# A change to a kernel

A Trainium2 kernel in raw Bass. Each change is traced through the code before it is run; then its result is given, and at the end why.

## The inputs

From the reference program:

~~~python
kernel_name = 'mk_flamingo_gated_d4_seqx_r4_9e7516'
~~~

The reference program's inputs, by name, type and shape:

~~~text
x: float32 [8, 112, 1024]
ctx_4096: float32 [8, 375, 1024]
g_xattn: float32 [4]
g_ffn: float32 [4]
L0_xattn_Wq: float32 [1536, 1024]
L0_xattn_Wk: float32 [384, 1024]
L0_xattn_Wv: float32 [384, 1024]
L0_xattn_Wo: float32 [1024, 1536]
L0_ffn_qweight: int8 [1024, 1024]
L0_ffn_wparams: float32 [1024]
L0_ffn_bias: float32 [1024]
L1_xattn_Wq: float32 [1024, 1024]
L1_xattn_bq: float32 [1024]
L1_xattn_Wk: float32 [1024, 1024]
L1_xattn_bk: float32 [1024]
L1_ffn_Wq: float32 [64, 1024]
L1_ffn_Wr: float32 [48, 64]
L1_ffn_aux_keys: float32 [256, 64]
L1_ffn_aux_values: float32 [256, 1024]
L1_ffn_Wvd: float32 [64, 1024]
L1_ffn_Wvu: float32 [1024, 64]
L1_ffn_Wu1: float32 [256, 1024]
L1_ffn_bu1: float32 [256]
L1_ffn_Wu2: float32 [1, 256]
L1_ffn_bu2: float32 [1]
L1_ffn_gate_w1: float32 []
L1_ffn_gate_bias: float32 []
L1_ffn_log_rel: float32 [256]
L2_xattn_Wq: float32 [1024, 1024]
L2_xattn_Wk: float32 [1024, 256]
L2_xattn_Wv: float32 [1024, 256]
L2_xattn_Wo: float32 [1024, 1024]
L2_ffn_w_gate_up: float32 [8192, 1024]
L2_ffn_w_down: float32 [1024, 4096]
L3_xattn_affine_w: float32 [16]
L3_xattn_affine_b: float32 [1]
L3_ffn_gate_w: float32 [8, 1024]
L3_ffn_lora_A: float32 [8, 64, 1024]
L3_ffn_lora_B: float32 [8, 1024, 64]
~~~

## The kernel

This version passes the check below. Parts that the changes do not touch are left out, as marked.

~~~python
from contextlib import ExitStack
import concourse.bass as bass
from concourse import mybir
F32 = mybir.dt.float32
BF16 = mybir.dt.bfloat16
FP8 = mybir.dt.float8e4
I8 = mybir.dt.int8
U32 = mybir.dt.uint32
ALU = mybir.AluOpType
ACT = mybir.ActivationFunctionType
AX = mybir.AxisListType.X
B, Q, D = 8, 112, 1024
CTX = 375
P = 128
KC = D // P
PAIRS = B // 2
# ... lines 17 to 24 left out
        self.full = [ctx.enter_context(nc.semaphore(f"bank_full{k}")) for k in range(8)]
        self.free = [ctx.enter_context(nc.semaphore(f"bank_free{k}")) for k in range(8)]
        self.used = [0] * 8
class Turns:
    def __init__(self, banks, order, rounds):
        self.banks, self.at, self.per = banks, {}, [0] * 8
        for name, k in order:
            self.at[name] = (k, self.per[k])
            self.per[k] += 1
        self.start = list(banks.used)
        for k in range(8):
            banks.used[k] += rounds * self.per[k]
    def tile(self, name):
        return self.banks.tile[self.at[name][0]]
    def full(self, name):
        return self.banks.full[self.at[name][0]]
    def free(self, name):
        return self.banks.free[self.at[name][0]]
    def count(self, name, turn):
        k, n = self.at[name]
        return turn * self.per[k] + (self.start[k] + n + 1)
class Scope:
# ... lines 47 to 50 left out
    def sb(self, name, shape, dt=F32):
        return self.ctx.enter_context(self.nc.sbuf_tensor(f"{self.stage}_{name}", shape, dt))
    def sem(self, name):
        self.sems.append(self.nc.alloc_semaphore(f"{self.stage}_{name}"))
        return self.sems[-1]
# ... lines 56 to 74 left out
class GatherBuffers:
    def __init__(self, nc, ctx, numbers, A):
        self.numbers, self.A = numbers, A
        self.whole = ctx.enter_context(nc.sbuf_tensor("gather_whole", [P, 16, 4096], FP8))
        flat = self.whole[:].rearrange("p u n -> p (u n)")
        self.spread = flat[:, 0:32768].bitcast(BF16).rearrange("p (c n) -> p c n", c=4)
# ... lines 81 to 95 left out
        self.identb = s.sb("identb", [P, P], BF16)
# ... lines 97 to 101 left out
def setup(nc, C, banks, g_xattn, g_ffn, masks):
    with ExitStack() as ctx:
# ... lines 104 to 120 left out
        def _(pe):
            for k in range(8):
                pe.sem_inc(banks.free[k], 1)
def stream_x(sp, x, x_in, x_out, x_loaded, x_done, x_stored):
    for s in range(2):
        sp.dma_start(x[:, s, :], x_in[s]).then_inc(x_loaded[s], 16)
    def store(b, p, s):
        sp.wait_ge(x_done, b + 1)
        sp.dma_start(x_out[b], x[:, s, :]).then_inc(x_stored[s], 16)
        sp.wait_ge(x_stored[s], p * 16 + 16)
# ... lines 131 to 140 left out
def stream_ahead(sp, x, z, x_in, x_out, x_loaded, z_loaded, x_done, x_stored, z_used, at_last):
    for s in range(2):
        sp.dma_start(x[:, s, :], x_in[s]).then_inc(x_loaded[s], 16)
    def pair(p, last):
# ... lines 145 to 150 left out
        for s in range(2):
            sp.wait_ge(x_done, p * 2 + (s + 1))
            sp.dma_start(x_out[p * 2 + s], x[:, s, :]).then_inc(x_stored[s], 16)
            sp.wait_ge(x_stored[s], p * 16 + 16)
# ... lines 155 to 186 left out
class Nearest:
# ... lines 188 to 197 left out
    def credits(self, dve):
        dve.sem_inc(self.xy_free, self.slots)
        dve.sem_inc(self.sq_free, len(self.work))
        dve.sem_inc(self.rank_stored, 16)
# ... lines 202 to 206 left out
    def begin(self, dve, b, slot, turn):
        dve.wait_ge(self.xy_loaded[slot], turn * 32 + 32)
# ... lines 209 to 217 left out
    def sort(self, dve, b, slot, i, k):
# ... lines 219 to 234 left out
        if i == n - 1:
            dve.sem_inc(self.xy_free, 1)
            dve.sem_inc(self.rank_ready, 1)
    def store(self, eng, b):
        t0, n = self.tiles[0], len(self.tiles)
        eng.wait_ge(self.rank_ready, b + 1)
        eng.dma_start(self.ranks[b][:, t0:t0 + n, :].rearrange("p t k -> p (t k)"), self.rank[:].rearrange("p t a k -> p (t a k)"))\
           .then_inc(self.rank_stored, 16)
# ... lines 243 to 253 left out
def quantised_ffn(nc, C, banks, gate, x_in, x_out, qweightT, wparams, bias, ahead):
# ... lines 255 to 257 left out
    with ExitStack() as ctx:
        s_ = Scope(nc, ctx, "qffn")
# ... lines 260 to 272 left out
        q_ready, qT_ready, bias_added, x_done, x_stored = (
            s_.sem(n) for n in ("q_ready", "qT_ready", "bias_added", "x_done", "x_stored"))
# ... lines 275 to 278 left out
        def _(sp):
# ... lines 280 to 289 left out
            for b in range(B):
                sp.wait_ge(x_done, b + 1)
                sp.dma_start(x_out[b], x[:, b, :]).then_inc(x_stored, 16)
                if b == 1:
                    sp.wait_ge(x_stored, 32)
                    ahead.load(sp, "z")
            sp.wait_ge(x_stored, 16 * B)
        @block.vector
        def _(dve):
# ... lines 299 to 326 left out
            def finished(b):
                dve.wait_ge(bias_added, b + 1)
                for n in range(2):
                    t = ("y", b, n)
                    dve.wait_ge(turns.full(t), turns.count(t, 0))
                    dve.scalar_tensor_tensor(out=turns.tile(t)[0:Q, :], in0=turns.tile(t)[0:Q, :], scalar=ascale[:, b, :],
                                             in1=wp[:, n * 512:(n + 1) * 512], op0=ALU.mult, op1=ALU.mult)
                dve.drain()
                for n in range(2):
                    t = ("y", b, n)
                    c = slice(n * 512, (n + 1) * 512)
                    op = dve.tensor_tensor(x[:, b, c], turns.tile(t)[0:Q, :], x[:, b, c], ALU.add)
                    op.then_inc(turns.free(t), 1)
                dve.drain().then_inc(x_done, 1)
# ... lines 341 to 376 left out
        def _(act):
# ... lines 378 to 383 left out
            def cast(i):
                act.copy(w[:, i * KP:(i + 1) * KP, :], w8[:, i * KP:(i + 1) * KP, :]).then_inc(w_cast, 1)
# ... lines 386 to 393 left out
            for b in range(B):
# ... lines 395 to 403 left out
                act.copy(qT[:, b % 2, :, :], o[:, 0:KC * Q].rearrange("p (k q) -> p k q", k=KC)).then_inc(turns.free(t), 1)
# ... lines 405 to 415 left out
def turn_rows(pe, C, turns, src, name, s, p, n=2):
# ... lines 417 to 423 left out
def copy_turned(act, turns, dst, name, s, p, ready, n=2):
# ... lines 425 to 438 left out
def plain_attention(nc, C, banks, gate, x_in, x_out, A, nearest, early, ahead):
    SCALE = float(D) ** -0.5
    with ExitStack() as ctx:
        s_ = Scope(nc, ctx, "plain")
# ... lines 443 to 455 left out
        x_stored = [s_.sem(f"x_stored{i}") for i in range(2)]
# ... lines 457 to 534 left out
        def _(act):
# ... lines 536 to 538 left out
            def pair(p, last):
# ... lines 540 to 570 left out
                points.store(act, p * 2 + 1)
                if not last:
# ... lines 573 to 577 left out
        def _(dve):
            for s in range(2):
                dve.sem_inc(ctx_free[s], 1)
            points.credits(dve)
            norm.in_place(dve, z, z_loaded, 0, z_ready)
            def pair(p, last):
# ... lines 584 to 607 left out
                if not last:
                    norm.in_place(dve, z, z_loaded, p + 1, z_ready)
                for s in range(2):
                    dve.wait_ge(x_loaded[s], p * 16 + 16)
                    for h in range(2):
                        t = ("o", s, h)
                        c = slice(h * 512, (h + 1) * 512)
# ... lines 615 to 620 left out
def memory_ffn(nc, C, banks, gate, x_in, x_out, A, early, ahead):
    BOT, RDIM, NSLOT, HU = 64, 48, 256, 256
    TAU_LOW, TAU_HIGH, EARLY_EXIT = 0.5, 2.0, 0.05
    with ExitStack() as ctx:
        s_ = Scope(nc, ctx, "mem")
# ... lines 626 to 653 left out
        max_ready, w_ready, wT_ready, v_ready, x_done, x_stored = (
            s_.sem(n) for n in ("max_ready", "w_ready", "wT_ready", "v_ready", "x_done", "x_stored"))
        order = [(("zT", 0, s, h), h) for s in range(2) for h in range(2)] + [(("query", 0), 2), (("hid", 0), 3), ("rk", 4), ("av", 5)]
        order += [("lsum", 6), (("rq", 0), 2)]
        for p in range(PAIRS):
            order += [(("scores", p, 0), 6), (("scores", p, 1), 7), (("learned", p), 3)]
            if p + 1 < PAIRS:
                order += [(("zT", p + 1, s, h), h) for s in range(2) for h in range(2)] + [(("query", p + 1), 2), (("hid", p + 1), 3)]
            order += [(("wT", p, 0), 4), (("wT", p, 1), 5), (("v", p), 7)]
            if p + 1 < PAIRS:
                order.append((("rq", p + 1), 2))
            order += [(("o", p, s, h), (4, 5, 0, 1)[2 * s + h]) for s in range(2) for h in range(2)]
        turns = Turns(banks, order, 1)
# ... lines 667 to 673 left out
        def _(sp):
# ... lines 675 to 678 left out
            for dst, src in tables:
                sp.dma_start(dst[:], src).then_inc(table_loaded, 16)
# ... lines 681 to 684 left out
            for b in range(B):
                sp.wait_ge(x_done, b + 1)
                sp.dma_start(x_out[b], x[b]).then_inc(x_stored, 16)
            sp.wait_ge(x_stored, 16 * B)
        @block.gpsimd
        def _(pool):
            for dst, src in small:
                pool.dma_start(dst[:], src).then_inc(small_loaded, 16)
        @block.tensor
        def _(pe):
            def turned(p):
                for s in range(2):
                    pe.wait_ge(z_ready, p * 2 + (s + 1))
                    zs = z[:, 2 * (p % 2) + s]
                    for h in range(2):
                        t = ("zT", p, s, h)
                        pe.wait_ge(turns.free(t), turns.count(t, 0))
                        for k in range(4):
                            c = (4 * h + k) * P
                            mm = pe.transpose(turns.tile(t)[:, k * Q:(k + 1) * Q], zs[:, c:c + P], C.ident[0:Q, 0:Q])
                        mm.then_inc(turns.full(t), 1)
# ... lines 706 to 784 left out
            turned(0)
# ... lines 786 to 790 left out
            for p in range(PAIRS):
                more = p + 1 < PAIRS
                scores(p)
                if more:
                    turned(p + 1)
# ... lines 796 to 805 left out
        def _(act):
            def turned(p):
                if p > 0:
                    act.wait_ge(turns.full(("hid", p - 1)), turns.count(("hid", p - 1), 0))
                for s in range(2):
                    for h in range(2):
                        t = ("zT", p, s, h)
                        act.wait_ge(turns.full(t), turns.count(t, 0))
                        act.activation(zT[:, 4 * h:4 * h + 4, s * Q:(s + 1) * Q], turns.tile(t)[:, 0:4 * Q].rearrange("p (k q) -> p k q", k=4),
                                       ACT.Copy).then_inc(turns.free(t), 1)
                    act.drain().then_inc(zT_ready, 1)
# ... lines 817 to 834 left out
            for dst, src in projections:
                act.dma_start(dst[:], src).then_inc(proj_loaded, 16)
            act.wait_ge(var_ready, 1)
            act.activation(std[:, 0:2], std[:, 0:2], ACT.Sqrt).then_inc(std_ready, 1)
            turned(0)
# ... lines 840 to 855 left out
            for p in range(PAIRS):
                more = p + 1 < PAIRS
                if more:
                    turned(p + 1)
# ... lines 860 to 878 left out
        def _(dve):
# ... lines 880 to 886 left out
            def variances(first, last):
                dve.drain()
                dve.tensor_scalar(std[:, first:last], mv[:, first:last, 1], EPS, None, ALU.add).then_inc(var_ready, 1)
            def coefficients(first, last, n):
                r = slice(first, last)
# ... lines 892 to 961 left out
            for p in range(PAIRS):
# ... lines 963 to 981 left out
                if p + 2 < PAIRS:
# ... lines 983 to 993 left out
                for s in range(2):
                    b = 2 * p + s
                    for h in range(2):
                        t = ("o", p, s, h)
                        c = slice(h * 512, (h + 1) * 512)
# ... lines 999 to 1003 left out
def latent_attention(nc, C, banks, gate, x_in, x_out, A, nearest):
    H, KV, HD = 16, 4, 96
    G = H // KV
    S = CTX + Q
# ... lines 1008 to 1011 left out
    with ExitStack() as ctx:
        s_ = Scope(nc, ctx, "latent")
# ... lines 1014 to 1016 left out
        hT = s_.sb("hT", [P, KC, S])
# ... lines 1018 to 1028 left out
        x_stored = [s_.sem(f"x_stored{i}") for i in range(2)]
# ... lines 1030 to 1032 left out
        max_ready, exp_ready, sum_ready, probs_ready, pT_ready, half_done, oT_ready, y_ready, x_done = (
            s_.sem(n) for n in ("max_ready", "exp_ready", "sum_ready", "probs_ready", "pT_ready", "half_done", "oT_ready",
# ... lines 1035 to 1039 left out
        turns = Turns(banks, order, B)
        block = ctx.enter_context(nc.Block())
        def every(eng, sequence):
            with eng.Fori(0, PAIRS - 1) as p:
                for s in range(2):
                    sequence(p, s, False)
            for s in range(2):
                sequence(PAIRS - 1, s, s == 1)
        @block.sync
        def _(sp):
            def load_x(b, s):
                sp.dma_start(x[:, s, :], x_in[b]).then_inc(x_loaded[s], 16)
            def load_rest(b):
                sp.wait_ge(hT_free, b + 1)
                sp.dma_start(hT[:, :, 0:CTX], A["ctxT"][b].rearrange("(k p) n -> p k n", p=P)).then_inc(ctx_loaded, 16)
# ... lines 1055 to 1059 left out
            def sequence(p, s, last):
                b = p * 2 + s
                if not last:
                    load_rest(b + 1)
                sp.wait_ge(x_done, b + 1)
                sp.dma_start(x_out[b], x[:, s, :]).then_inc(x_stored[s], 16)
                sp.wait_ge(x_stored[s], p * 16 + 16)
                if not isinstance(p, int):
                    load_x(b + 2, s)
            every(sp, sequence)
            points.stored(sp)
        @block.gpsimd
        def _(pool):
            pool.sem_inc(y_free, 1)
# ... lines 1074 to 1077 left out
            with pool.Fori(0, PAIRS) as p:
                for s in range(2):
                    for h in range(H):
                        pool.wait_ge(sum_ready, (p * 2 + s) * H + (h + 1))
                        pool.sem_inc(passed, 1)
# ... lines 1083 to 1087 left out
                    pool.sem_inc(y_free, 1)
        @block.tensor
        def _(pe):
# ... lines 1091 to 1096 left out
            def sequence(b):
# ... lines 1098 to 1100 left out
                for i in range(CTILES):
                    fill(("v", i), b, lambda k: hT[:, k, i * CT:(i + 1) * CT], lambda k: wv[:, k, :], CT, DK, KC)
                pe.wait_ge(zT_ready, b + 1)
                fill(("v", 3), b, lambda k: hT[:, k, CTX:S], lambda k: wv[:, k, :], Q, DK, KC)
                pe.wait_ge(wk_loaded, 16)
                for i in range(3):
                    fill(("k", i), b, lambda k: wk[:, k, i * P:(i + 1) * P], lambda k: hT[:, k, :], P, S, KC)
                pe.wait_ge(wq_loaded, 16)
                def queries(i):
                    t = ("qT", i)
                    pe.wait_ge(turns.free(t), turns.count(t, b))
                    for c in range(3):
                        for k in range(KC):
                            mm = pe.matmul(turns.tile(t)[:, c * Q:(c + 1) * Q], wq[:, k, (3 * i + c) * P:(3 * i + c + 1) * P],
                                           hT[:, k, CTX:S], start=(k == 0), stop=(k == KC - 1))
# ... lines 1116 to 1119 left out
                def outputs(i):
# ... lines 1121 to 1128 left out
                    mm.then_inc(turns.full(t) if half else half_done, 1)
# ... lines 1130 to 1166 left out
            with pe.Fori(0, B) as b:
                sequence(b)
        @block.scalar
        def _(act):
# ... lines 1171 to 1173 left out
            def sequence(p, s, last):
                b = p * 2 + s
                def empty(t, dst, src, scale=1.0):
                    act.wait_ge(turns.full(t), turns.count(t, b))
                    act.activation(dst, src, ACT.Copy, scale=scale).then_inc(turns.free(t), 1)
                copy_turned(act, turns, hT[:, :, CTX:S], "zT", 0, b, zT_ready)
# ... lines 1180 to 1194 left out
                def queries(i):
# ... lines 1196 to 1204 left out
                    if i == 3:
                        act.sem_inc(hT_free, 1)
# ... lines 1207 to 1229 left out
                points.store(act, b)
                outputs(KV - 2)
                if not last:
# ... lines 1233 to 1235 left out
                if not last:
# ... lines 1237 to 1241 left out
            every(act, sequence)
        @block.vector
        def _(dve):
            dve.sem_inc(hT_free, 1)
            points.credits(dve)
            def begun(b, slot, turn):
                dve.wait_ge(x_loaded[slot], turn * 16 + 16)
# ... lines 1249 to 1254 left out
            def sequence(p, s, last):
                b = p * 2 + s
                for i in range(2, 5):
                    points.sort(dve, b, 0, i, (5 * s + i) % 2)
                for step in range(H + 3):
                    h = step
                    if h < H:
                        t = ("S", h)
                        dve.wait_ge(turns.full(t), turns.count(t, b))
                        dve.tensor_reduce(nmax[:, h:h + 1], turns.tile(t)[0:Q, 0:S], AX, ALU.max, negate=True)\
                           .then_inc(max_ready, 1)
                    h = step - 1
                    if 0 <= h < H:
                        dve.wait_ge(exp_ready, b * H + (h + 1))
                        dve.reciprocal(rsum[:, h:h + 1], rsum[:, h:h + 1]).then_inc(sum_ready, 1)
                    h = step - 3
                    if h >= 0:
                        i = h // 2
                        t = ("pT", h)
                        dve.wait_ge(turns.full(t), turns.count(t, b))
                        if h % 2 == 0 and i >= 2:
                            if i % 2 == 0:
                                dve.wait_ge(half_done, b * KV + (i // 2))
                            else:
                                dve.wait_ge(turns.full(("o", i // 2 - 1)), turns.count(("o", i // 2 - 1), b))
                        dve.tensor_copy(pT[0:CT, i % 2, 0:3, h % 2, :], turns.tile(t)[0:CT, 0:3 * Q].rearrange("p (k q) -> p k q", k=3))
                        dve.tensor_copy(pT[0:Q, i % 2, 3, h % 2, :], turns.tile(t)[0:Q, 3 * Q:4 * Q]).then_inc(turns.free(t), 1)
                        dve.drain().then_inc(pT_ready, 1)
                if not last:
                    begun(b + 1, 1 - s, p + s)
            every(dve, sequence)
def grouped_attention(nc, C, banks, gate, x_in, x_out, A, wall, scales, codes, early, nearest, numbers, spare):
    HD, QUADS = 32, 8
# ... lines 1288 to 1292 left out
    PLAN = [([("k0", 0, 4)], ["w0"], [("k0", 4, 6)], [("k0", 6, 8), "w1", "o"]),
# ... lines 1294 to 1300 left out
    with ExitStack() as ctx:
        s_ = Scope(nc, ctx, "grouped")
# ... lines 1303 to 1324 left out
        x_stored = [s_.sem(f"x_stored{i}") for i in range(2)]
# ... lines 1326 to 1354 left out
        for g in range(BEGIN, END):
            first, middle, ahead, last = PLAN[g % QUADS]
            def uses(items):
                for item in items:
# ... lines 1359 to 1363 left out
                    elif t[0] == "qT":
                        order.extend([(("qT", t[1], i), 6 + i) for i in range(2)])
                    elif t[0] == "o":
# ... lines 1367 to 1373 left out
            uses(first)
# ... lines 1375 to 1380 left out
            uses(last)
        turns = Turns(banks, order, 1)
# ... lines 1383 to 1386 left out
        def _(sp):
# ... lines 1388 to 1405 left out
            for b in range(-1, B + 1):
# ... lines 1407 to 1419 left out
                if b >= 1:
                    sp.wait_ge(x_done, b)
                    sp.dma_start(x_out[b - 1], x[:, (b - 1) % 2, :]).then_inc(x_stored[(b - 1) % 2], 16)
                    if b + 1 < B:
                        sp.wait_ge(x_stored[(b - 1) % 2], (b - 1) // 2 * 16 + 16)
# ... lines 1425 to 1440 left out
            for i in range(2):
                sp.wait_ge(x_stored[i], 16 * PAIRS)
                sp.wait_ge(code_stored[i], 32 * 3 * PAIRS)
        @block.tensor
        def _(pe):
# ... lines 1446 to 1454 left out
            def do(items, g):
                for item in items:
# ... lines 1457 to 1462 left out
                    elif kind == "w":
# ... lines 1464 to 1466 left out
                        for k in range(KC):
                            mm = pe.transpose(o[:, k * P:(k + 1) * P], rounded[:, i % 2, k * P:(k + 1) * P], C.identb[:])
                        mm.then_inc(turns.full(t), 1)
                    elif kind == "k":
# ... lines 1471 to 1475 left out
                    elif kind == "v":
                        chunks(t, item, lambda k: cT[n % 2][:, k, i * CT:(i + 1) * CT], lambda k: wv[:, k, :], CT, DKV)
                    elif kind == "zT":
                        pe.wait_ge(z_ready, n + 1)
                        turn_rows(pe, C, turns, z, "zT", n, 0)
                    elif kind == "q":
                        pe.wait_ge(zT_ready, n + 1)
                        chunks(t, item, lambda k: zT[:, k, :], lambda k: wq[:, k, i * 512:(i + 1) * 512], Q, 512)
                    elif kind == "qT":
# ... lines 1485 to 1489 left out
            def scored(g):
# ... lines 1491 to 1494 left out
                for j in range(4):
                    t = ("S", g, j)
                    r = slice(j * HD, (j + 1) * HD)
# ... lines 1498 to 1500 left out
            def turned(g, k):
                t = ("pT", g, k)
                if k == 0:
                    pe.wait_ge(probs_ready, 4 * g + 4)
                pe.wait_ge(turns.free(t), turns.count(t, 0))
                for j in range(4):
                    mm = pe.transpose(turns.tile(t)[0:CT, j * Q:(j + 1) * Q], pr[:, g % 2, j, k * CT:(k + 1) * CT], C.ident[0:Q, 0:Q])
                mm.then_inc(turns.full(t), 1)
# ... lines 1509 to 1522 left out
            for g in range(BEGIN, END):
                first, middle, ahead, last = PLAN[g % QUADS]
# ... lines 1525 to 1528 left out
                do(first, g)
                if 0 <= g - 1 < N:
                    turned(g - 1, 0)
                    turned(g - 1, 1)
                do(middle, g)
                do(ahead, g)
                if 0 <= g - 1 < N:
                    turned(g - 1, 2)
                do(last, g)
        @block.scalar
        def _(act):
            def empty(t, dst, src, scale=1.0):
                act.wait_ge(turns.full(t), turns.count(t, 0))
                act.activation(dst, src, ACT.Copy, scale=scale).then_inc(turns.free(t), 1)
            def do(items, g):
                for item in items:
# ... lines 1545 to 1550 left out
                    elif kind == "w":
# ... lines 1552 to 1557 left out
                        act.copy(o, turns.tile(t)[:].bitcast(BF16).rearrange("p (k c) -> p k c", c=P), saturate=False)\
# ... lines 1559 to 1561 left out
                    elif kind == "k":
                        empty(t, kT[:, n % 2, i, :], turns.tile(t)[:, 0:CTX])
                        act.drain().then_inc(k_ready, 1)
                    elif kind == "v":
# ... lines 1566 to 1568 left out
                    elif kind == "zT":
                        copy_turned(act, turns, zT, "zT", n, 0, zT_ready)
                    elif kind == "q":
# ... lines 1572 to 1574 left out
                    elif kind == "qT":
# ... lines 1576 to 1595 left out
            for g in range(BEGIN, END):
                first, middle, ahead, last = PLAN[g % QUADS]
# ... lines 1598 to 1604 left out
                do(first, g)
# ... lines 1606 to 1609 left out
                do(last, g)
# ... lines 1611 to 1618 left out
        def _(dve):
# ... lines 1620 to 1628 left out
            def scaled(u):
                slot, m = u % 2, 4 if u % 3 < 2 else 1
                sc, rs = scale[:, slot, 0:m], rscale[:, slot, 0:m]
                if m == 1:
                    dve.tensor_reduce(sc, part[:], AX, ALU.max)
                    dve.drain()
                divide(dve, sc, rs, 7.0)
                dve.tensor_scalar(sc, sc, 1e-8, None, ALU.max)
                dve.drain()
                dve.reciprocal(rs, sc)
# ... lines 1639 to 1672 left out
            def result(n, i):
                t = ("y", n, i)
                c = slice(i * 512, (i + 1) * 512)
# ... lines 1676 to 1682 left out
            def numbered():
# ... lines 1684 to 1690 left out
                for b in range(B):
                    one = slice(b * P, (b + 1) * P)
# ... lines 1693 to 1700 left out
            for g in range(BEGIN, END):
                first, middle, ahead, last = PLAN[g % QUADS]
# ... lines 1703 to 1720 left out
                rounded_for(last, g)
# ... lines 1722 to 1728 left out
def hadamard_ffn(nc, C, banks, gate, x_in, x_out, A, scales, codes, gather, early):
    F, NF, STEPS = 4096, 32, 8
    G = NF // STEPS
    with ExitStack() as ctx:
        s_ = Scope(nc, ctx, "ffn")
        wgu, wd = gather.whole, s_.sb("wd", [P, 8, F], FP8)
        sgu, sd = s_.sb("sgu", [P, 16, 4]), s_.sb("sd", [P, 8, 4])
        had = s_.sb("had", [P, P])
        sdb = s_.sb("sdb", [Q, D])
        x, z = s_.sb("x", [Q, 2, D]), s_.sb("z", [Q, D])
        ha, hb = s_.sb("ha", [Q, F]), s_.sb("hb", [Q, F])
        y = s_.sb("y", [Q, 512])
        q, hq = s_.sb("q", [Q, D], BF16), s_.sb("hq", [Q, F], BF16)
        qT, hqT = s_.sb("qT", [P, KC, Q], BF16), s_.sb("hqT", [P, NF, Q], BF16)
        h = s_.sb("h", [P, NF, Q])
        gs, sl, us = (s_.sb(n, [P, 2, G, Q]) for n in ("gs", "sl", "us"))
        sxb = s_.sb("sxb", [P, Q])
        rsx, rsh, sx, sh = (*(s_.sb(n, [Q, 1]) for n in ("rsx", "rsh")), *(s_.sb(n, [Q, 2]) for n in ("sx", "sh")))
# ... lines 1747 to 1751 left out
        x_stored = [s_.sem(f"x_stored{i}") for i in range(2)]
        q_ready, qT_ready, gs_ready, sl_ready, us_ready, h_ready = (
            s_.sem(n) for n in ("q_ready", "qT_ready", "gs_ready", "sl_ready", "us_ready", "h_ready"))
        ha_ready, ha_free, hq_ready, hqT_ready, x_done = (
            s_.sem(n) for n in ("ha_ready", "ha_free", "hq_ready", "hqT_ready", "x_done"))
        prep = Turns(banks, [(("sd", i), 6 + i) for i in range(2)], 1)
        order = [("xT", 0), ("sx", 1)]
        for j in range(STEPS):
            order += [(("g", j), 2 * (j % 2)), (("u", j), 2 * (j % 2) + 1)]
# ... lines 1761 to 1766 stand in the diff
            with eng.Fori(0, PAIRS - 2) as p:
                for s in range(2):
                    sequence(p * 2 + (1 + s), 1 - s, p + s, False, True, True)
            for b in range(B - 3, B):
                sequence(b, b % 2, b // 2, False, b + 1 < B, b + 2 < B)
        @block.sync
        def _(sp):
            sp.dma_start(z[:], x_in[0]).then_inc(z_loaded, 16)
# ... lines 1775 to 1781 left out
            sp.dma_start(wd[:].bitcast(U32), codes[16:24].rearrange("u p w -> p u w")).then_inc(wd_loaded, 16)
# ... lines 1783 to 1786 left out
            def store(b, slot, turn):
                sp.wait_ge(x_done, b + 1)
                sp.dma_start(x_out[b], x[:, slot, :]).then_inc(x_stored[slot], 16)
                sp.wait_ge(x_stored[slot], turn * 16 + 16)
            def sequence(b, slot, turn, first, gate_up, quantise):
                if quantise:
                    sp.wait_ge(q_ready, b + 2)
                    sp.dma_start(z[:], x_in[b + 2]).then_inc(z_loaded, 16)
                if not first:
                    store(b - 1, 1 - slot, turn + (slot - 1))
                    if gate_up:
                        sp.dma_start(x[:, 1 - slot, :], x_in[b + 1]).then_inc(x_loaded[1 - slot], 16)
# ... lines 1799 to 1805 stand in the diff
                t = "xT"
                pe.wait_ge(q_ready, b + 1)
                pe.wait_ge(ahead.free(t), ahead.count(t, b))
                o = ahead.tile(t)[:].bitcast(BF16)
                for k in range(KC):
                    mm = pe.transpose(o[:, k * Q:(k + 1) * Q], q[:, k * P:(k + 1) * P], C.identb[0:Q, 0:Q])
                mm.then_inc(ahead.full(t), 1)
                t = "sx"
                pe.wait_ge(ahead.free(t), ahead.count(t, b))
                pe.matmul(ahead.tile(t)[:, 0:Q], sx[:, slot:slot + 1].broadcast_to([Q, P]), C.ident[0:Q, 0:Q], start=True, stop=True)\
                  .then_inc(ahead.full(t), 1)
            def gate_and_up(b, between=lambda j: None):
                pe.wait_ge(qT_ready, b + 1)
                for j in range(STEPS):
                    between(j)
                    for name, u0 in (("g", 0), ("u", 8)):
                        t = (name, j)
                        pe.wait_ge(ahead.free(t), ahead.count(t, b))
                        pe.sem_inc(passed, 1)
# ... lines 1825 to 1841 left out
            def turned(b, tiles):
                pe.wait_ge(hq_ready, b + 1)
                for i in tiles:
                    t = ("hT", i)
                    pe.wait_ge(behind.free(t), behind.count(t, b))
                    o = behind.tile(t)[:].bitcast(BF16)
                    for c in range(8):
                        mm = pe.transpose(o[:, c * Q:(c + 1) * Q], hq[:, (8 * i + c) * P:(8 * i + c + 1) * P], C.identb[0:Q, 0:Q])
                    mm.then_inc(behind.full(t), 1)
            def down(b, i):
                if i == 0:
                    pe.wait_ge(hqT_ready, b + 1)
                t = ("y", i)
                pe.wait_ge(behind.free(t), behind.count(t, b))
                pe.sem_inc(passed, 1)
                for c in range(NF):
# ... lines 1858 to 1864 stand in the diff
                    pe.wait_ge(turns.free(t), turns.count(t, b))
# ... lines 1866 to 1871 stand in the diff
                    entered(b + 1, 1 - slot)
                if not first:
# ... lines 1874 to 1888 stand in the diff
                act.wait_ge(ahead.full("xT"), ahead.count("xT", b))
                act.copy(qT[:], ahead.tile("xT")[:].bitcast(BF16)[:, 0:KC * Q].rearrange("p (k q) -> p k q", k=KC))\
                   .then_inc(ahead.free("xT"), 1)
                act.wait_ge(ahead.full("sx"), ahead.count("sx", b))
                if not isinstance(b, int) or b > 0:
                    act.wait_ge(gs_ready, b * STEPS)
                act.activation(sxb[:], ahead.tile("sx")[:, 0:Q], ACT.Copy).then_inc(ahead.free("sx"), 1)
                act.drain().then_inc(qT_ready, 1)
            def gate_and_up(b, quantise):
                for j in range(STEPS):
                    if j == STEPS - 1 and quantise:
# ... lines 1900 to 1909 left out
                    act.sem_inc(passed, 1)
# ... lines 1911 to 1919 left out
            for i in range(2):
                t = ("sd", i)
                act.wait_ge(prep.full(t), prep.count(t, 0))
                act.activation(sdb[:, i * 512:(i + 1) * 512], prep.tile(t)[0:Q, :], ACT.Copy,
                               scale=C.gates[0:Q, gate:gate + 1]).then_inc(prep.free(t), 1)
            act.drain().then_inc(sdb_ready, 1)
            def turned(b, tiles):
                for i in tiles:
                    t = ("hT", i)
                    act.wait_ge(behind.full(t), behind.count(t, b))
                    act.copy(hqT[:, 8 * i:8 * i + 8, :], behind.tile(t)[:].bitcast(BF16)[:, 0:8 * Q].rearrange("p (c q) -> p c q", c=8))\
                       .then_inc(behind.free(t), 1)
                if 3 in tiles:
                    act.drain().then_inc(hqT_ready, 1)
            def sequence(b, slot, turn, first, gate_up, quantise):
                act.wait_ge(ha_free, b + 1)
                for i in range(8):
# ... lines 1937 to 1942 stand in the diff
                if gate_up:
                    entered(b + 1)
                if not first:
                    turned(b - 1, (2, 3))
# ... lines 1947 to 1953 stand in the diff
        def _(pool):
            def product(b, j):
                pool.wait_ge(sl_ready, b * STEPS + (j + 1))
                pool.wait_ge(us_ready, b * STEPS + (j + 1))
                pool.tensor_tensor(h[:, G * j:G * j + G, :], sl[:, j % 2], us[:, j % 2], ALU.mult).then_inc(h_ready, 1)
            for j in range(STEPS):
                product(0, j)
            def sequence(b, slot, turn, first, gate_up, quantise):
                if gate_up:
                    for j in range(STEPS):
                        product(b + 1, j)
            rounds(pool, sequence)
# ... lines 1966 to 1971 left out
        def _(dve):
            def reduced(src, scale, rscale, unit=None):
                dve.tensor_reduce(scale, src, AX, ALU.max, apply_absolute_value=True)
                dve.drain()
                divide(dve, scale, rscale, 7.0)
                if unit is not None:
                    dve.tensor_scalar(scale, scale, 2.0 ** -6, unit, ALU.mult, ALU.mult)
                    dve.drain()
                dve.tensor_scalar(scale, scale, 1e-8, None, ALU.max)
                dve.drain()
                dve.reciprocal(rscale, scale)
                dve.drain()
                if unit is not None:
                    dve.tensor_scalar(rscale, rscale, 2.0 ** -6, unit, ALU.mult, ALU.mult)
                    dve.drain()
            def integers(dst, src, rscale):
                dve.tensor_scalar(src, src, rscale, MAGIC, ALU.mult, ALU.add)
                dve.drain()
                return dve.tensor_scalar(dst, src, MAGIC, 7.0, ALU.subtract, ALU.min)
# ... lines 1991 to 1993 left out
            def quantised(b, slot):
                norm.scale(dve, z[:], z[:], 0, b)
                dve.drain()
                if not isinstance(b, int) or b > 0:
                    dve.wait_ge(ahead.full("sx"), ahead.count("sx", b - 1))
                reduced(z[:], sx[:, slot:slot + 1], rsx[:])
                integers(q[:], z[:], rsx[:]).then_inc(q_ready, 1)
            def step(b, j):
                t = ("g", j)
                if j == 0:
                    dve.wait_ge(qT_ready, b + 1)
                dve.wait_ge(ahead.full(t), ahead.count(t, b))
                if j >= 2 or not isinstance(b, int) or b > 0:
                    dve.wait_ge(h_ready, b * STEPS + (j - 1))
# ... lines 2008 to 2016 stand in the diff
            statistics(0)
            quantised(0, 0)
            dve.wait_ge(sgu_loaded, 16)
            for j in range(STEPS):
                if j == STEPS - 1:
                    statistics(1)
# ... lines 2023 to 2045 stand in the diff
                dve.sem_inc(ha_free, 1)
                reduced(hb[:], sh[:, slot:slot + 1], rsh[:], sx[:, slot:slot + 1])
                if gate_up:
                    step(b + 1, 5)
                if not first:
                    finished(b - 1, 1 - slot, turn + (slot - 1), 0)
                if gate_up:
                    step(b + 1, 6)
                if quantise:
                    statistics(b + 2)
                if gate_up:
                    step(b + 1, 7)
                if not first:
                    t = ("hT", 3)
                    dve.wait_ge(behind.full(t), behind.count(t, b - 1))
# ... lines 2061 to 2071 stand in the diff
    RA, ROWS, AR = R * NA, CH + NA, KC * R
    U = B * K
    NE, RANK = 8, 64
    RE = NE * RANK
    ROUNDS = U + 12 + 22
    with ExitStack() as ctx:
        s_ = Scope(nc, ctx, "points")
        s_.sems += early.loaded.values()
        rest_x, z = s_.sb("x", [Q, B - 1, D]), s_.sb("z", [Q, 2, NA * CH])
# ... lines 2081 to 2083 left out
        count, penalty, bias = consts[:, 8:9], consts[:, 9:9 + RA], consts[:, 72:73]
# ... lines 2085 to 2089 left out
        spread, onehot = gather.spread, s_.sb("onehot", [P, 3, D], BF16)
# ... lines 2091 to 2099 left out
        h, hT = s_.sb("h", [Q, RE]), s_.sb("hT", [P, RE // P, Q])
# ... lines 2101 to 2105 left out
        flat_ready, flat_stored, x_stored, zeroed = (s_.sem(n) for n in ("flat_ready", "flat_stored", "x_stored", "zeroed"))
# ... lines 2107 to 2116 left out
        for u in range(ROUNDS):
# ... lines 2118 to 2120 left out
            if k % 4 == 1 and 1 < u <= U + 1:
                order.append((("turn", u // 4 - 1), 3))
# ... lines 2123 to 2128 left out
            for m, t in steps(u):
# ... lines 2130 to 2135 left out
                if t == 13:
                    order.append((("hT", m, 0), 5))
# ... lines 2138 to 2140 left out
        turns = Turns(banks, order, 1)
# ... lines 2142 to 2153 left out
        def _(pe):
# ... lines 2155 to 2173 left out
            def turned(i):
                t = ("turn", i)
                pe.wait_ge(val_ready, 4 * i + 4)
                pe.wait_ge(turns.free(t), turns.count(t, 0))
                for j in range(4):
                    mm = pe.transpose(turns.tile(t)[0:AR, j * P:(j + 1) * P], val[:, (4 * i + j) % K].rearrange("p r t -> p (r t)"),
                                      C.ident[:])
                mm.then_inc(turns.full(t), 1)
# ... lines 2182 to 2196 left out
            def experts(m, t):
# ... lines 2198 to 2208 left out
                if t == 13:
                    pe.wait_ge(h_ready, m + 1)
                    turn_rows(pe, C, turns, h, "hT", m, 0, n=1)
                if t == 15:
                    pe.wait_ge(hT_ready, m + 1)
                if 15 <= t < 19:
                    i = (t - 15) // 2
                    k = (t - 15) % 2 * 2
                    part_of(("o", m, i), hT, lambda k: bT[:, k, i * 512:(i + 1) * 512], [k, k + 1], 512)
            pe.wait_ge(wsel_ready, 1)
            tabled(0)
            for u in range(ROUNDS):
# ... lines 2221 to 2223 left out
                if k % 4 == 1 and 1 < u <= U + 1:
                    turned(u // 4 - 1)
# ... lines 2226 to 2232 left out
        def _(act):
            def turned(i):
                t = ("turn", i)
                act.wait_ge(turns.full(t), turns.count(t, 0))
                op = act.activation(flat[:, i // 4 % 2, :, i % 4 * 4:i % 4 * 4 + 4],
                                    turns.tile(t)[0:AR, :].rearrange("a (j n) -> a n j", j=4), ACT.Copy)
                op.then_inc(turns.free(t), 1)
                if i % 4 == 3:
                    b = i // 4
                    act.drain().then_inc(flat_ready, 1)
                    act.wait_ge(flat_ready, b + 1)
                    act.dma_start(flat_dram[b % 2], flat[:, b % 2].rearrange("a n k -> a (n k)")).then_inc(flat_stored, 16)
# ... lines 2245 to 2248 left out
            def scaled(out, src, i, n, ready):
                act.wait_ge(shift_ready, n + 1)
                act.activation(out, src, ACT.Identity, bias=shift[:, i, :], scale=norm.rstd[:, i, :]).then_inc(ready, 1)
            def experts(m, t):
# ... lines 2253 to 2263 left out
                if t == 14:
                    copy_turned(act, turns, hT, "hT", m, 0, hT_ready, n=1)
                if t == 21:
                    act.wait_ge(x_done, m + 1)
                    act.dma_start(x_out[m], x[m]).then_inc(x_stored, 16)
# ... lines 2269 to 2273 left out
            for u in range(ROUNDS):
# ... lines 2275 to 2277 left out
                if k % 4 == 1 and 1 < u <= U + 1:
                    turned(u // 4 - 1)
# ... lines 2280 to 2287 left out
            act.wait_ge(x_stored, 16 * B)
        @block.vector
        def _(dve):
# ... lines 2291 to 2314 left out
            def marked(u):
# ... lines 2316 to 2319 left out
                dve.tensor_scalar(onehot[0:ROWS, u % 3], spread[0:ROWS, c, k % 4 * D:(k % 4 + 1) * D], count[0:ROWS], None, ALU.is_equal)\
                   .then_inc(onehot_ready, 1)
            def kept(u):
                b, k = u // K, u % K
                t = ("look", u)
                if k % 4 == 0 and b >= 1:
                    v = ("turn", 4 * (b - 1) + k // 4)
# ... lines 2327 to 2363 left out
            def experts(m, t):
# ... lines 2365 to 2381 left out
                if t in (18, 20):
                    g = ("o", m, (t - 18) // 2)
                    c = slice((t - 18) * 256, (t - 18) * 256 + 512)
# ... lines 2385 to 2470 left out
def program(nc, A, x_in, x_out):
    with ExitStack() as ctx:
        banks = Banks(nc, ctx)
        C = Consts(nc, ctx)
        setup(nc, C, banks, A["g_xattn"], A["g_ffn"], A)
# ... lines 2476 to 2483 left out
        latent_attention(nc, C, banks, 0, x[0], x[1], A, idx)
        with ExitStack() as one:
            mem = early(one, "mem", {"x": ([Q, 2, D], [x[3][b] for b in range(2)])}, wu1T="L1_ffn_Wu1T")
            with ExitStack() as two:
                plain = early(two, "plain", {"z": ([Q, 2, D], [x[2][b] for b in range(2)])}, wq="L1_xattn_WqT", wk="L1_xattn_Wk")
                quantised_ffn(nc, C, banks, 4, x[1], x[2], A["L0_ffn_qweightT"], A["L0_ffn_wparams"], A["L0_ffn_bias"], plain)
                plain_attention(nc, C, banks, 1, x[2], x[3], A, idx, plain, mem)
            with ExitStack() as two:
                grouped = early(two, "grouped", {"ctx0": ([P, KC, CTX], A["ctxT"][0].rearrange("(k p) n -> p k n", p=P))},
                                wk="L2_xattn_Wk", wv="L2_xattn_Wv", wq="L2_xattn_Wq", wo="L2_xattn_Wo")
                memory_ffn(nc, C, banks, 5, x[3], x[4], A, mem, grouped)
                grouped_attention(nc, C, banks, 2, x[4], x[5], A, A["L2_weights"], scales, codes, grouped, idx, numbers, mem.sb)
        with ExitStack() as two:
            gather = GatherBuffers(nc, two, numbers, A)
            points = early(two, "points", {"x0": ([Q, D], x[6][0]), "consts": ([P, 73], A["L3_gather_consts"]),
                                           "gT": ([P, KC, 8], fold(A["L3_ffn_gate_wT"]))})
            hadamard_ffn(nc, C, banks, 6, x[5], x[6], A, scales, codes, gather, points)
            gather_experts(nc, C, banks, 3, 7, x[6], x_out, A, gather, points)
# ... lines 2502 to 2511 left out
~~~

## The check

Each version is built for the chip and then run in the instruction-level simulator with its race detector on. The run must end, and the outputs must be finite and agree with the reference within bounds. A version can fail by a data race, a semaphore race, a deadlock, NaN or inf, wrong values, a read of memory that it has not written, or a refusal by the build. The simulator fills memory that was never written with NaN and refuses most reads of bytes that still belong to an earlier tile. The race detector takes semaphore waits and drains, with what follows from them, as order. Queue order serves between TensorE's matmuls and transposes, except in the row-tile case below; on another engine it does not order a compute instruction's write after an earlier compute instruction's read, whatever the distance. It also counts as data races, when nothing orders them, two engines on one PSUM bank and 32-partition quadrant, reads included; two matmuls from different row tiles of one tiling mode into one bank and quadrant; and two Pool instructions in which different Q7 cores both read or both write the same 16 partitions, the cores being counted from each operand's start partition. A wait on an engine's compute instruction covers its earlier compute instructions. Most reads of SBUF or PSUM bytes last written under another tensor's name are refused, padding included.

## Change 1, to the kernel above

~~~diff
--- before.py
+++ after.py
@@ -1761,6 +1761,8 @@
         ahead = Turns(banks, order, B)
         turns = Turns(banks, [(("h", i), 4 + i % 2) for i in range(8)], B)
         behind = Turns(banks, [(("hT", i), 6 + i % 2) for i in range(4)] + [(("y", i), 6 + i) for i in range(2)], B)
+        tail = Turns(banks, [(("hT", i), 4 + i % 2) for i in range(4)] + [(("y", i), 2 + i) for i in range(2)], 1)
+        ha_part, hq_part, hqT_part, half_done = (s_.sem(n) for n in ("ha_part", "hq_part", "hqT_part", "half_done"))
         block = ctx.enter_context(nc.Block())
         def rounds(eng, sequence):
             sequence(0, 0, 0, True, True, True)
@@ -1799,7 +1801,11 @@
                 if gate_up and not quantise:
                     early.load(sp)
             rounds(sp, sequence)
-            store(B - 1, 1, PAIRS - 1)
+            for i in range(2):
+                c = slice(i * 512, (i + 1) * 512)
+                sp.wait_ge(half_done, i + 1)
+                sp.dma_start(x_out[B - 1][:, c], x[:, 1, c]).then_inc(x_stored[1], 16)
+            sp.wait_ge(x_stored[1], PAIRS * 16 + 16)
         @block.tensor
         def _(pe):
             def entered(b, slot):
@@ -1858,7 +1864,7 @@
                     mm = pe.matmul(behind.tile(t)[0:Q, :], hqT[:, c, :], wd[:, 4 * i:4 * i + 4, c * P:(c + 1) * P],
                                    start=(c == 0), stop=(c == NF - 1))
                 mm.then_inc(behind.full(t), 1)
-            def sequence(b, slot, turn, first, gate_up, quantise):
+            def spread(b):
                 for i in range(8):
                     t = ("h", i)
                     pe.wait_ge(h_ready, b * STEPS + (i + 1))
@@ -1866,6 +1872,9 @@
                     for c in range(4):
                         mm = pe.matmul(turns.tile(t)[0:Q, c * P:(c + 1) * P], h[:, 4 * i + c, :], had[:], start=True, stop=True)
                     mm.then_inc(turns.full(t), 1)
+            def sequence(b, slot, turn, first, gate_up, quantise):
+                if gate_up:
+                    spread(b)
                 if not first:
                     turned(b - 1, (0, 1))
                 if gate_up:
@@ -1874,15 +1883,31 @@
                     turned(b - 1, (2, 3))
                 if gate_up:
                     gate_and_up(b + 1, lambda j: down(b - 1, 0) if j == 4 and not first else None)
+                    if not quantise:
+                        spread(b + 1)
                     if not first:
                         down(b - 1, 1)
                 else:
                     for i in range(2):
                         down(b - 1, i)
             rounds(pe, sequence)
-            turned(B - 1, range(4))
+            for i in range(4):
+                t = ("hT", i)
+                pe.wait_ge(hq_part, i + 1)
+                pe.wait_ge(tail.free(t), tail.count(t, 0))
+                o = tail.tile(t)[:].bitcast(BF16)
+                for c in range(8):
+                    mm = pe.transpose(o[:, c * Q:(c + 1) * Q], hq[:, (8 * i + c) * P:(8 * i + c + 1) * P], C.identb[0:Q, 0:Q])
+                mm.then_inc(tail.full(t), 1)
             for i in range(2):
-                down(B - 1, i)
+                t = ("y", i)
+                pe.wait_ge(tail.free(t), tail.count(t, 0))
+                for c in range(NF):
+                    if i == 0 and c % 8 == 0:
+                        pe.wait_ge(hqT_part, c // 8 + 1)
+                    mm = pe.matmul(tail.tile(t)[0:Q, :], hqT[:, c, :], wd[:, 4 * i:4 * i + 4, c * P:(c + 1) * P],
+                                   start=(c == 0), stop=(c == NF - 1))
+                mm.then_inc(tail.full(t), 1)
         @block.scalar
         def _(act):
             def entered(b):
@@ -1937,6 +1962,8 @@
                     t = ("h", i)
                     act.wait_ge(turns.full(t), turns.count(t, b))
                     act.activation(ha[:, i * 512:(i + 1) * 512], turns.tile(t)[0:Q, :], ACT.Copy).then_inc(turns.free(t), 1)
+                    if not gate_up and i % 2 == 1:
+                        act.drain().then_inc(ha_part, 1)
                 act.drain().then_inc(ha_ready, 1)
                 if not first:
                     turned(b - 1, (0, 1))
@@ -1947,7 +1974,12 @@
                 if gate_up:
                     gate_and_up(b + 1, quantise)
             rounds(act, sequence)
-            turned(B - 1, range(4))
+            for i in range(4):
+                t = ("hT", i)
+                act.wait_ge(tail.full(t), tail.count(t, 0))
+                act.copy(hqT[:, 8 * i:8 * i + 8, :], tail.tile(t)[:].bitcast(BF16)[:, 0:8 * Q].rearrange("p (c q) -> p c q", c=8))\
+                   .then_inc(tail.free(t), 1)
+                act.drain().then_inc(hqT_part, 1)
         def sides(k):
             return (ha, hb) if k % 2 == 0 else (hb, ha)
         @block.gpsimd
@@ -2008,9 +2040,9 @@
                 dve.tensor_tensor(gs[:, j % 2], ahead.tile(t)[:, 0:G * Q].rearrange("p (i n) -> p i n", i=G),
                                   sxb[:].unsqueeze(1).broadcast_to([P, G, Q]), ALU.mult).then_inc(ahead.free(t), 1)
                 dve.drain().then_inc(gs_ready, 1)
-            def butterfly(b, k):
+            def butterfly(k, columns=slice(0, F)):
                 src, dst = sides(k)
-                sa, sc = (v[:].rearrange("q (m two c) -> q m two c", two=2, c=P << k) for v in (src, dst))
+                sa, sc = (v[:, columns].rearrange("q (m two c) -> q m two c", two=2, c=P << k) for v in (src, dst))
                 dve.tensor_tensor(sc[:, :, 0], sa[:, :, 0], sa[:, :, 1], ALU.add)
                 dve.tensor_tensor(sc[:, :, 1], sa[:, :, 0], sa[:, :, 1], ALU.subtract)
             dve.sem_inc(ha_free, 1)
@@ -2023,23 +2055,30 @@
                 step(0, j)
             quantised(1, 1)
             dve.wait_ge(sdb_ready, 1)
-            def finished(b, slot, turn, i):
+            def finished(b, slot, turn, i, last=False):
                 if i == 0:
                     dve.wait_ge(x_loaded[slot], turn * 16 + 16)
                 t = ("y", i)
                 c = slice(i * 512, (i + 1) * 512)
-                dve.wait_ge(behind.full(t), behind.count(t, b))
-                dve.scalar_tensor_tensor(out=y[:], in0=behind.tile(t)[0:Q, :], scalar=sh[:, slot:slot + 1], in1=sdb[:, c],
-                                         op0=ALU.mult, op1=ALU.mult).then_inc(behind.free(t), 1)
+                if last:
+                    dve.wait_ge(tail.full(t), tail.count(t, 0))
+                    dve.scalar_tensor_tensor(out=y[:], in0=tail.tile(t)[0:Q, :], scalar=sh[:, slot:slot + 1], in1=sdb[:, c],
+                                             op0=ALU.mult, op1=ALU.mult).then_inc(tail.free(t), 1)
+                else:
+                    dve.wait_ge(behind.full(t), behind.count(t, b))
+                    dve.scalar_tensor_tensor(out=y[:], in0=behind.tile(t)[0:Q, :], scalar=sh[:, slot:slot + 1], in1=sdb[:, c],
+                                             op0=ALU.mult, op1=ALU.mult).then_inc(behind.free(t), 1)
                 dve.drain()
                 dve.tensor_tensor(x[:, slot, c], x[:, slot, c], y[:], ALU.add)
                 dve.drain()
-                if i == 1:
+                if last:
+                    dve.sem_inc(half_done, 1)
+                elif i == 1:
                     dve.sem_inc(x_done, 1)
             def sequence(b, slot, turn, first, gate_up, quantise):
                 dve.wait_ge(ha_ready, b + 1)
                 for k in range(5):
-                    butterfly(b, k)
+                    butterfly(k)
                     if gate_up:
                         step(b + 1, k)
                     dve.drain()
@@ -2061,11 +2100,32 @@
                 integers(hq[:], hb[:], rsh[:]).then_inc(hq_ready, 1)
                 if quantise:
                     quantised(b + 2, slot)
-                if not first:
+                if not first and quantise:
                     finished(b - 1, 1 - slot, turn + (slot - 1), 1)
-            rounds(dve, sequence)
+            def last_sequence():
+                for i in range(4):
+                    columns = slice(i * 1024, (i + 1) * 1024)
+                    dve.wait_ge(ha_part, i + 1)
+                    for k in range(3):
+                        butterfly(k, columns)
+                        dve.drain()
+                    if i == 2:
+                        finished(B - 3, 1, PAIRS - 2, 1)
+                for k in range(3, 5):
+                    butterfly(k)
+                    dve.drain()
+                reduced(hb[:], sh[:, 1:2], rsh[:], sx[:, 1:2])
+                finished(B - 2, 0, PAIRS - 1, 0)
+                t = ("hT", 3)
+                dve.wait_ge(behind.full(t), behind.count(t, B - 2))
+                for i in range(4):
+                    columns = slice(i * 1024, (i + 1) * 1024)
+                    integers(hq[:, columns], hb[:, columns], rsh[:]).then_inc(hq_part, 1)
+                finished(B - 2, 0, PAIRS - 1, 1)
+            rounds(dve, lambda b, slot, turn, first, gate_up, quantise:
+                   sequence(b, slot, turn, first, gate_up, quantise) if gate_up else last_sequence())
             for i in range(2):
-                finished(B - 1, 1, PAIRS - 1, i)
+                finished(B - 1, 1, PAIRS - 1, i, True)
 def gather_experts(nc, C, banks, gate, gate_ffn, x_in, x_out, A, gather, early):
     K, R, CH = 16, Q // 16, 114
     NA = -(-D // CH)
~~~

### Trace

1. The diff in order.
   - `tail` Turns added: hT on banks 4,5, y on banks 2,3. Four new semaphores: `ha_part, hq_part, hqT_part, half_done`.
   - sync: the last store is split in two column halves on `half_done`.
   - PE: the Hadamard loop becomes `spread(b)`, and `spread(b + 1)` is issued early when `not quantise`. The end loops use `tail`.
   - ACT: `ha_part` every two copies of the last row, and a piecewise hT tail.
   - DVE: `butterfly(k, columns)`, `finished(..., last)`, the last `finished(b - 1, ..., 1)` guarded by `quantise`, and a new `last_sequence`.

2. Trips with B=8, PAIRS=4. `rounds` gives b=0, then b=1..4 from the loop, then 5 (gate_up, quantise both true), 6 (true, false), 7 (false, false). PE b=6 therefore runs spread(6), turned(5), gate_and_up(7), spread(7), down(5,1). PE b=7 runs turned(6), down(6,0), down(6,1). Each row is spread once, as h_ready counts 57..64 for row 7.

3. Bank counts. `tail` is constructed after `ahead`, `turns` and `behind`, so its `start` includes their total. Bank 4 has hT 0,2 and bank 5 has hT 1,3, each freed by ACT. Banks 2 and 3 have one y each, freed by DVE. Each use waits for start+n+1, the initial credit plus all earlier frees, and the next stage starts from the raised `used`. The last users of banks 4,5 are the row 7 h tiles, and of banks 2,3 the row 7 gate tiles. Counts agree.

4. Store counts. Rows 1,3,5 bring `x_stored[1]` to 48, and two halves add 32, giving 80 = PAIRS*16+16. No intermediate value is waited on between the two halves. `x_done` reaches 7, which is what store(6) wants. `half_done` is raised after a drain, so each DMA reads a finished half.

5. Can the early spread and the late `finished(5,...,1)` lock up? `act.wait_ge(ha_free, 8)` is met by the initial credit plus sequences 0..6. ACT then copies the eight h tiles without needing `last_sequence`, so ha_part reaches 4 and PE passes spread(7) to down(5,1). DVE at i == 2 finds y(5,1) full and frees bank 7. PE turned(6) goes on, ACT copies, down(6,0) runs, and DVE's finished(6,0) proceeds. hq_part then feeds the tail. No cycle appears.

6. Butterfly values. Piece i covers columns 1024*i to 1024*i+1023, exactly h tiles 2i and 2i+1. The k=0,1,2 group widths are 256, 512 and 1024, so all fit in a piece. k=3,4 run over all of F. The directions are ha→hb, hb→ha, ha→hb, hb→ha, ha→hb, and `reduced(hb[:])` reads the right side. finished(5, slot 1) reads `sh[:,1:2]` before `reduced` rewrites it. Values hold.

7. hq and hqT reuse. DVE waits `behind.full(("hT", 3))` for row 6 before writing hq, which covers PE's earlier transposes. ACT's tail copies into hqT wait on `tail.full`, issued by PE after down(6,1), so the old matmul reads are covered. PE reads each quarter after `hqT_part`, behind a drain. These accesses are ordered.

8. DVE neighbours at the boundary between b=6 and b=7, since a `finished` call with its drains was removed there. Sequence 6 now ends with `integers(hq[:], hb[:], rsh[:]).then_inc(hq_ready, 1)`. quantise is false, so neither `quantised` nor `finished(5, ..., 1)` follows. The last instruction of `integers` is `dve.tensor_scalar(dst, src, MAGIC, 7.0, ...)`, a read of all of hb. Next come `dve.wait_ge(ha_part, 1)` and `butterfly(0, columns)`, whose first `dve.tensor_tensor(sc[:, :, 0], ...)` writes hb in columns 0..1023. Does anything order that write after the read?
   - No drain stands between them. The first drain in `last_sequence` comes after the two writes.
   - Before the change, finished(5,1) with `dve.drain()` stood in that place. On b≤5 `quantised` also has drains.
   - Queue order on this engine does not order a write after an earlier read under the check. The Trainium skill's Vector engine page likewise says that the pipeline drain after each operation is no data fence.

9. Could `ha_part` carry the order through other engines? It comes from ACT's drain after copying row 7's h tiles 0,1. ACT waited for ha_free 8, raised before `reduced` in sequence 6, and for turns.full from spread(7). PE's spread(7) waits on h_ready and turns.free. Ahead of it in PE order are turned(5), needing hq_ready 6, down(5,0), needing hqT_ready 6, and gate_and_up(7). The value produced by the final integers is hq_ready 7, and its printed waiter is `turned(6)`, which PE issues in sequence 7, after spread(7). Pool's product(7,j) waits on sl_ready and us_ready for row 7. DVE's contribution to the gate path is step(7,j), and step(7,7) is issued before that `integers`. Nothing printed in this chain contains the completion of the hb read. finished(5,1), with its drains, comes only at i == 2, after hb's columns 0..3071 have been written.

10. Other DVE pairs, briefly. Within `last_sequence` each butterfly is followed by a drain. In the four quarter integers, each quarter's in-place write touches columns different from the preceding quarter's read. `rsh` is rewritten after many drains. These close.

11. Weighing. Semaphore totals, banks and values come out right. The unclosed place is the write of hb by row 7's first butterfly after row 6's final read of hb, on the same Vector queue, with the separating drain moved away. It follows from the printed order on every schedule, so a data race on SBUF hb is the forecast.

Verdict before the run: it fails with a data race (chance of passing: 6 in 100).

### Result

The version failed with a data race.

~~~text
RaceCondition: Single-core race (core 0)
WRITE(ffn_hb) without proper synchronization with prior op READ(ffn_hb) which is DVE instruction #2741, but this WRITE is only synchronized with DVE instructions through #2740.
Prior Instruction I-20431 : DVE TensorScalarPtr out=[dt.bfloat16@ffn_hq_set:[[4096, 112], [1, 4096]]] in=[dt.float32@ffn_hb_set:[[4096, 112], [1, 4096]], 12582912, 7] op0=AluOpType.subtract reverse0=False op1=AluOpType.min reverse1=False apply_transpose=False is_tensor_scalar_addr=False is_scalar_tensor_tensor=False is_tensor_tensor_scan=False negate_second_output=False  update:S[ffn_hq_ready]++1
Current Instruction I-20433 : DVE TensorTensor wait:S[ffn_ha_part]>=1 out=[dt.float32@ffn_hb_set:[[4096, 112], [256, 4], [1, 128]]] in=[dt.float32@ffn_ha_set:[[4096, 112], [256, 4], [1, 128]], dt.float32@ffn_ha_set+128:[[4096, 112], [256, 4], [1, 128]]] op=AluOpType.add 
~~~

## Trying a fix

Step 8 found this: DVE #2741 is the closing TensorScalarPtr of row 6's `integers`, reading `ffn_hb`; I-20433, waiting on `ffn_ha_part` at 1, is row 7's first butterfly write. A drain opening `last_sequence` must cover #2741; no other printed place shows the slip.

~~~diff
--- before.py
+++ after.py
@@ -2104,4 +2104,5 @@
                     finished(b - 1, 1 - slot, turn + (slot - 1), 1)
             def last_sequence():
+                dve.drain()
                 for i in range(4):
                     columns = slice(i * 1024, (i + 1) * 1024)
~~~

The drain follows row 6's last read of hb and precedes row 7's first write, so it orders all four pieces. It waits for earlier Vector work only and raises no semaphore, so no count moves and no lock-up can arise. The risk is a second fault hidden by the first, for instance in the tail or in left-out lines; the recounted reuses of ha, hq, hqT, y and the banks are ordered, so a pass is likely. Chance of passing: 90 in 100.

The patched version deadlocked.

~~~text
DeadlockException: Deadlock detected!
simulate(): machine quiescent with 46 timeline(s) still parked — deadlock:
  core 0 I-20574: parked on SemWait { wait: SyncWait { sync_type: semaphore, id: 148, ant_name: Some("points_onehot_ready"), wait_mode: sem_ge_imm, wait_value: Some(4), wait_reg: None }, receive_overhead_ns: 0 }
  core 0 I-20665: parked on DeviceAcquire { device: Engine { engine: PE, component: WAIT_STAGE }, role: OTHER, parts: DeviceParts { mask: 65535, mode: 0 } }
  core 0 I-20665: parked on SemWait { wait: SyncWait { sync_type: semaphore, id: 114, ant_name: Some("bank_free6"), wait_mode: sem_ge_imm, wait_value: Some(190), wait_reg: None }, receive_overhead_ns: 29 }
  core 0 I-20666: parked on DeviceAcquire { device: Engine { engine: PE, component: WAIT_STAGE }, role: OTHER, parts: DeviceParts { mask: 65535, mode: 0 } }
[cut]
~~~

### A second try, on top of the first

The race on `ffn_hb` is gone; a fault it hid now shows, in the next stage. The cut message has I-20665 parked on `bank_free6` for 190 and I-20574 on `points_onehot_ready` for 4, likely a consequence. `behind` puts hT 0, hT 2 and y 0 on bank 6, and hT 1, hT 3 and y 1 on bank 7, for B = 8 rounds. Change 1 moved row 7's six uses to `tail`, on banks 4, 5, 2 and 3, so `behind` runs for rows 0 to 6 only. `banks.used` still grows by 24 on each of banks 6 and 7, against 21 uses, and the points stage waits for three frees that never come. Step 3 missed this. The reservation must be B - 1 rounds; `ahead` and `turns` still run all eight.

~~~diff
--- before.py
+++ after.py
@@ -1761,5 +1761,5 @@
         ahead = Turns(banks, order, B)
         turns = Turns(banks, [(("h", i), 4 + i % 2) for i in range(8)], B)
-        behind = Turns(banks, [(("hT", i), 6 + i % 2) for i in range(4)] + [(("y", i), 6 + i) for i in range(2)], B)
+        behind = Turns(banks, [(("hT", i), 6 + i % 2) for i in range(4)] + [(("y", i), 6 + i) for i in range(2)], B - 1)
         tail = Turns(banks, [(("hT", i), 4 + i % 2) for i in range(4)] + [(("y", i), 2 + i) for i in range(2)], 1)
         ha_part, hq_part, hqT_part, half_done = (s_.sem(n) for n in ("ha_part", "hq_part", "hqT_part", "half_done"))
~~~

With seven rounds, banks 6 and 7 each rise by 21, which matches both the fills and the frees, so the next stage's first waits are met. `count` within `behind` does not use the round total, and `tail` holds neither bank, so nothing inside this stage moves. What remains is a fault in the points stage or in values that the deadlock hid; that stage is unchanged, and its bank counts then agree again. Chance of passing: 93 in 100.

The patched version passed the check.

The runs confirm both repairs: the drain removed the race, and B - 1 the deadlock; no chip ran it. In place of the drain, `dve.wait_ge(hq_ready, B - 1)` would serve too. The 24 and 21 of the second try count `behind` alone; `prep` adds one per bank, so the stage's totals are 25 and 22. "Likely a consequence" rests on left-out lines, as do the points stage's uses of bank 6 and the value 190.

## Why change 1 failed

The race turns on the check's rule that queue order on this engine does not order a write after an earlier read; before the change, the drains in `finished(5, ..., 1)` gave that order. The deadlock turns on `Turns`: it reserves rounds in advance, so each must be used where a later stage takes the bank. These runs do not show harm from the race on a chip: the stale reads that the Trainium skill's Vector engine page measures are reads after writes, and this race is a write after a read.

The trace in hindsight. The forecast of a data race was right. Step 8 decided it, and step 9 closed the path through `ha_part`.

Step 3 is false in "Counts agree". It checked the banks that `tail` takes, and not banks 6 and 7, which row 7 leaves: the rounds that `behind` reserved there were one too many. Step 11 repeats this in "Semaphore totals, banks and values come out right". Step 3 is also loose on bank 3, whose last user before `tail` is row 7's up tile, `("u", 7)`, not a gate tile; no count changes by it. The first try showed the result, a deadlock in the points stage.

The pass of the patched version supports the deciding parts of steps 4 to 7.

To carry over. When a change drops or moves a call, on every trip or only on some, list the drains and waits inside it, and check that each pair of conflicting accesses they ordered is still ordered by some drain or wait. When one trip's tiles move to another bank plan, recount the uses the old plan still reserves.
